# A change to a kernel

A Trainium2 kernel in raw Bass. Each change is traced through the code before it is run; then its result is given, and at the end why.

## The inputs

From the reference program:

~~~python
kernel_name = 'mk_flamingo_gated_d1_seqx_r2_f8ad22'
~~~

The reference program's inputs, by name, type and shape:

~~~text
x: float32 [2, 2048, 512]
ctx_1024: float32 [2, 77, 512]
g_xattn: float32 [1]
g_ffn: float32 [1]
L0_xattn_Wq: float32 [512, 512]
L0_xattn_bq: float32 [512]
L0_xattn_Wk: float32 [512, 512]
L0_xattn_bk: float32 [512]
L0_xattn_Wv: float32 [512, 512]
L0_xattn_bv: float32 [512]
L0_ffn_router_gate: float32 [512, 8]
L0_ffn_gate_w: float32 [8, 512, 2048]
L0_ffn_up_w: float32 [8, 512, 2048]
L0_ffn_down_w: float32 [8, 2048, 512]
~~~

## The kernel

This version passes the check below. Parts that the changes do not touch are left out, as marked.

~~~python
import concourse.bass as bass
from concourse import mybir
from contextlib import ExitStack
f32 = mybir.dt.float32
f32r = mybir.dt.float32r
bf16 = mybir.dt.bfloat16
i32 = mybir.dt.int32
ALU = mybir.AluOpType
ACT = mybir.ActivationFunctionType
AX = mybir.AxisListType
P = 128
B, S, H = 2, 2048, 512
T = B * S
KV = 77
E = 8
TOPK = 2
I = 2048
CAP = int(1.25 * ((T * TOPK + E - 1) // E))
HC = H // P
NT = T // P
GT = 4
NG = NT // GT
ST = CAP // P
DROPPED = 1 << 20
EPS = 1e-5
IC = 256
NI = IC // P
NCH = I // IC
BLOCKS = [(0, 512), (512, 512), (1024, 256)]
UNITS = NI * len(BLOCKS)
XPREP = 3
TAIL = 1024
PIECE = 8
NP = NT // PIECE
GATHERS_EARLY = 4
AHEAD = 2
def flamingo_layer(nc, x, ctx_in, g_xattn, g_ffn, Wq, bq, Wk, bk, Wv, bv, router, gate_w, up_w, down_w, out):
    xn2_rows = nc.dram_tensor("xn2_rows", (T, H), f32, kind="Internal").ap()
    x_v = x.rearrange("b (t p) h -> p (b t) h", p=P)
    out_v = out[0:T, :].rearrange("(t p) h -> p t h", p=P)
    xn2_v = xn2_rows.rearrange("(t p) h -> p t h", p=P)
    def row(v):
        return v.rearrange("(a n) -> a n", a=1)
    whole = ExitStack()
    with whole:
        def keeper(ctx):
            def sb(name, shape, dt=f32):
                return ctx.enter_context(nc.sbuf_tensor(name, shape, dt))
            def pb(name, shape, dt=f32):
                return ctx.enter_context(nc.psum_tensor(name, shape, dt))
            def sem(name):
                return ctx.enter_context(nc.semaphore(name))
            return sb, pb, sem
        sb, pb, sem = keeper(whole)
        waited = {name: sem(f"waited_{name}") for name in ("pool", "dve", "pe")}
        def wait_alone(eng, s, value):
            name = {nc.gpsimd.engine: "pool", nc.vector.engine: "dve", nc.tensor.engine: "pe"}[eng.engine]
            eng.wait_ge(s, value)
            eng.sem_inc(waited[name], 1)
        ident = sb("ident", [P, P])
        ffn_tanh = sb("ffn_tanh", [P, 1])
        gather_row = sb("gather_row", [P, (E + AHEAD) * ST], i32)
        scatter_row = sb("scatter_row", [P, (E + AHEAD) * ST], i32)
        slot_gate = sb("slot_gate", [P, (E + AHEAD) * ST])
        n_kept = sb("n_kept", [P, E], i32)
        pos = sb("pos", [P, (E + AHEAD) * NT])
        low = sb("low", [P, (E + AHEAD) * NT])
        gate_head = sb("gate_head", [P, (E + AHEAD) * NT], f32r)
        gate_rest = sb("gate_rest", [P, (E + AHEAD) * NT])
        token = sb("token", [P, NT])
        slot_no = sb("slot_no", [P, P])
        tile_edge = sb("tile_edge", [P, ST + 1])
# ... lines 73 to 81 left out
        MARKS, READS = 7, 6
        def mark_piece(e, c, number, hot, facts, buffers=1):
            dve = nc.vector
            grid = [P, PIECE, ST]
            edges = [P, PIECE, ST + 1]
            at = e * NT + c * PIECE
            if not isinstance(number, int) or number >= buffers:
                dve.wait_ge(tallied, number + (2 - buffers))
            if not isinstance(number, int) or number > 0:
                dve.wait_ge(marked, number * MARKS)
            dve.tensor_tensor(hot[:, :, :], slot_no[:, :].unsqueeze(1).to_broadcast([P, PIECE, P]),
                              low[:, bass.ds(at, PIECE)].unsqueeze(2).to_broadcast([P, PIECE, P]),
                              ALU.is_equal).then_inc(marked, 1)
            dve.tensor_tensor(at_least[:, :, :], pos[:, bass.ds(at, PIECE)].unsqueeze(2).to_broadcast(edges),
                              tile_edge[:, :].unsqueeze(1).to_broadcast(edges), ALU.is_ge).then_inc(marked, 1)
            dve.wait_ge(marked, number * MARKS + 2)
            dve.tensor_tensor(in_tile[:, :, :], at_least[:, :, 0:ST], at_least[:, :, 1:ST + 1], ALU.subtract)\
               .then_inc(marked, 1)
            dve.wait_ge(marked, number * MARKS + 3)
            for n, fact in enumerate((token[:, bass.ds(c * PIECE, PIECE)],
                                      gate_head[:, bass.ds(at, PIECE)].bitcast(f32),
                                      gate_rest[:, bass.ds(at, PIECE)])):
                dve.tensor_tensor(facts[:, :, :, n], in_tile[:, :, :], fact.unsqueeze(2).to_broadcast(grid),
                                  ALU.mult).then_inc(marked, 1)
            dve.tensor_copy(facts[:, :, :, 3], in_tile[:, :, :]).then_inc(marked, 1)
        def tally_marks(bank, c, hot, facts, tallied):
            for t in range(PIECE):
                last = nc.tensor.matmul(bank[:, bass.ds(c * (ST * 4), ST * 4)], hot[:, t, :],
                                        facts[:, t, :, :].rearrange("p a c -> p (a c)"),
                                        start=(t == 0), stop=(t == PIECE - 1))
            last.then_inc(tallied, 1)
        def tally_piece(bank, c, number, hot, facts):
            nc.tensor.wait_ge(marked, number * MARKS + MARKS)
            tally_marks(bank, c, hot, facts, tallied)
        def read_table(bank, e, number):
            dve = nc.vector
            at = bass.ds(e * ST, ST)
            if isinstance(number, int) and number == 0:
                dve.wait_ge(tallied, NP + 1)
            elif isinstance(number, int) and number == 1:
                dve.wait_ge(tallied_1, NP)
            else:
                dve.wait_ge(tallied, number * NP + 1)
            if not isinstance(number, int) or number > 0:
                dve.wait_ge(table_read, number * READS)
            dve.tensor_reduce(fact[:, :, :].rearrange("p a c -> p (a c)"),
                              bank[:, 0:NP * ST * 4].rearrange("p (n f) -> p f n", n=NP), AX.X, ALU.add)\
               .then_inc(table_read, 1)
            dve.wait_ge(table_read, number * READS + 1)
            dve.tensor_copy(gather_row[:, at], fact[:, :, 0]).then_inc(table_read, 1)
            dve.tensor_tensor(spare[:, :], fact[:, :, 3], trash_row[:, :], ALU.mult).then_inc(table_read, 1)
            dve.tensor_tensor(slot_gate[:, at], fact[:, :, 1], fact[:, :, 2], ALU.add).then_inc(table_read, 1)
            dve.wait_ge(table_read, number * READS + 3)
            dve.tensor_tensor(spare[:, :], trash_row[:, :], spare[:, :], ALU.subtract).then_inc(table_read, 1)
            dve.wait_ge(table_read, number * READS + 5)
            dve.tensor_tensor(scatter_row[:, at], fact[:, :, 0], spare[:, :], ALU.add).then_inc(table_read, 1)
        y = sb("y", [P, ST, H])
        first_row_in = [sem(f"first_row_in{t}") for t in range(ST)]
        def gather_first(t):
            nc.gpsimd.indirect_dma_start(y[:, t, :], None, xn2_rows,
                                         bass.IndirectOffsetOnAxis(ap=gather_row[:, t:t + 1], axis=0))\
              .then_inc(first_row_in[t], 16)
        w_raw = [sb(f"w_raw{c}", [P, 1024]) for c in range(3)]
        w_loaded = [sem(f"w_loaded{c}") for c in range(3)]
        def load_part(eng, e, c, part):
            if part < 2:
                src = (gate_w, up_w)[part][bass.ds(e, 1), :, bass.ds(c * IC, IC)].rearrange("a (k p) i -> p (a k) i", p=P)
                dst = w_raw[part][:, :].rearrange("p (k i) -> p k i", k=HC)
            else:
                src = down_w[bass.ds(e, 1), bass.ds(c * IC, IC), :].rearrange("a (k p) h -> p (a k) h", p=P)
                dst = w_raw[part][:, :].rearrange("p (k h) -> p k h", k=NI)
            eng.dma_start(dst, src).then_inc(w_loaded[part], 16)
        routing = whole.enter_context(ExitStack())
        sb, pb, sem = keeper(routing)
        logits = sb("logits", [P, NT, E])
        with ExitStack() as ctx:
            sb, pb, sem = keeper(ctx)
            XS = 4
# ... lines 160 to 165 left out
            def pair(name, shape):
                return [sb(f"{name}_{n}", shape) for n in range(2)]
# ... lines 168 to 173 left out
            half = sb("half", [P, GT])
# ... lines 175 to 185 left out
            KT = sb("KT", [P, HC, B * KV])
# ... lines 187 to 221 left out
            STEPS = NG + 4
            CTX_T, BQ_T, K_T = 0, B, B + 1
            WQ_T = K_T + HC
            BQ_K = WQ_T + HC
            A_ = BQ_K + 1
            V_ = A_ + HC
            ring = [op[0], op[1], sc[0].rearrange("p a n -> p (a n)"), sc[1].rearrange("p a n -> p (a n)")]
            def bank(i, cols, rows=P):
                return ring[i % 4][0:rows, 0:cols]
            def all_of(g):
                return (g + 1) * GT
# ... lines 233 to 273 left out
                def norm(g, mv, mv_done, veps, veps_done, negmean, rstd, rstd_done, shift, shift_done):
                    n = g % 2
                    pool.wait_ge(mv_done, all_of(g))
                    pool.tensor_scalar(veps[n][:, :], mv[n][:, :, 1], EPS, None, ALU.add).then_inc(veps_done, 1)
                    pool.tensor_scalar(negmean[n][:, :], mv[n][:, :, 0], -1.0, None, ALU.mult).then_inc(veps_done, 1)
                    pool.wait_ge(veps_done, 2 * g + 2)
                    pool.tensor_tensor(rstd[n][:, :], veps[n][:, :], half[:, :], ALU.pow).then_inc(rstd_done, 1)
                    pool.wait_ge(rstd_done, g + 1)
                    pool.tensor_tensor(shift[n][:, :], negmean[n][:, :], rstd[n][:, :], ALU.mult).then_inc(shift_done, 1)
# ... lines 283 to 289 left out
                def copy_out(i, dst, src):
                    dve.wait_ge(made, i + 1)
                    nc.vector.tensor_copy(dst, src).then_inc(copied_dve, 1)
                def statistics(g, src, stats, stats_done, mv, mv_done):
                    n = g % 2
                    for j in range(GT):
                        nc.vector.bn_stats(stats[n][:, j, :], src[:, j, :]).then_inc(stats_done, 1)
                    for j in range(GT):
                        dve.wait_ge(stats_done, g * GT + j + 1)
                        nc.vector.bn_aggr(mv[n][:, j, :], stats[n][:, j, :]).then_inc(mv_done, 1)
                def residual(g):
                    n = g % 2
                    dve.wait_ge(exp_done, all_of(g))
                    nc.vector.reciprocal(rsum[n][:, :], esum[n][:, :]).then_inc(rsum_done, 1)
                    dve.wait_ge(rsum_done, g + 1)
                    if g >= 2:
                        dve.wait_ge(x1_stored[n], 16 * (g // 2))
                        dve.wait_ge(xn2_ready, all_of(g - 2))
                    for j in range(GT):
                        dve.wait_ge(attn_done, g * GT + j + 1)
                        nc.vector.scalar_tensor_tensor(x1[n][:, j, :], op[j % 2][:, :], rsum[n][:, j:j + 1],
                                                       xg[g % XS][:, j, :], ALU.mult, ALU.add).then_inc(x1_done, 1)
# ... lines 312 to 361 left out
                def normalise(g, src, shift, shift_done, rstd, dst, ready):
                    act.wait_ge(shift_done, g + 1)
                    for j in range(GT):
                        nc.scalar.activation(dst[:, j, :], src[:, j, :], ACT.Identity, bias=shift[g % 2][:, j:j + 1],
                                             scale=rstd[g % 2][:, j:j + 1]).then_inc(ready, 1)
                def copy_out(i, dst, src):
                    act.wait_ge(made, i + 1)
                    nc.scalar.activation(dst, src, ACT.Copy).then_inc(copied_act, 1)
# ... lines 370 to 421 left out
                def copied(i):
                    pe.wait_ge(copied_dve if i % 2 else copied_act, i // 2 + 1)
                def free(i):
                    if i >= 4:
                        copied(i - 4)
# ... lines 427 to 468 left out
                def transpose(src, j, s):
                    for k in range(HC):
                        last = nc.tensor.transpose(tp[j % 2][:, k, :], src[:, j, k * P:(k + 1) * P], ident[:, :])
                    last.then_inc(s, 1)
                def scores(g, j):
                    batch = g // (NG // B)
                    keys = slice(batch * KV, (batch + 1) * KV)
                    pe.wait_ge(xnT_ready, g * GT + j + 1)
                    for k in range(HC):
                        nc.tensor.matmul(sc[g % 2][:, j, 0:KV], xnT[:, j, k, :], A_s[:, k, keys], start=(k == 0), stop=False)
                    nc.tensor.matmul(sc[g % 2][:, j, 0:KV], ones[0:1, 0:P], bqK[0:1, keys], start=False, stop=True)\
                      .then_inc(scores_done, 1)
                def attend(g, j):
                    pe.wait_ge(exT_ready, g + 1)
                    if g or j >= 2:
                        pe.wait_ge(x1_done, g * GT + j - 1)
                    nc.tensor.matmul(op[j % 2][:, :], exT[:, j, :], V_s[:, g // (NG // B), :], start=True, stop=True)\
                      .then_inc(attn_done, 1)
                def values():
                    pe.wait_ge(v_in, 16)
                    for b in range(B):
                        free(V_ + b)
                        dst = bank(V_ + b, H, KV)
                        for k in range(HC):
                            nc.tensor.matmul(dst, ctxT[:, k, b * KV:(b + 1) * KV], Wv_s[:, k, :],
                                             start=(k == 0), stop=False)
                        nc.tensor.matmul(dst, ones[0:1, 0:KV], bias_s[0:1, 2, :], start=False, stop=True)\
                          .then_inc(made, 1)
# ... lines 497 to 552 left out
        with ExitStack() as ctx:
            sb, pb, sem = keeper(ctx)
            TE = [P, NT, E]
# ... lines 556 to 578 left out
            before = sb("before", [P, P], bf16)
# ... lines 580 to 597 left out
            facts_1 = sb("facts_1", [P, NT, ST, 4], f32r)
            at_least_1 = sb("at_least_1", [P, NT, ST + 1])
            in_tile_1 = sb("in_tile_1", [P, NT, ST])
            one = sb("one", [P, 1])
            apart_done, hot_1_done = sem("apart_done"), sem("hot_1_done")
            at_least_1_done, facts_1_done = sem("at_least_1_done"), sem("facts_1_done")
            marks_ready = sem("marks_ready")
            within = pb("within", [P, 2, E, NT])[:, 0, :, :]
            totals = pb("totals", [P, 2, E, NT])[:, 0, :, :]
            table = [pb(f"table{n}", [P, 512]) for n in range(2)]
            consts = sem("consts")
            exp_in, exp_out = sem("exp_in"), sem("exp_out")
            step = sem("step")
# ... lines 611 to 615 left out
            N_CONSTS = 15
            BITS = 30
            @block.gpsimd
            def _(pool):
# ... lines 620 to 624 left out
                pool.iota(order[:, :], [[-1, E]], base=E, channel_multiplier=0,
                          allow_small_or_imprecise_dtypes=True).then_inc(consts, 1)
                pool.iota(token[:, :], [[P, NT]], base=0, channel_multiplier=1,
                          allow_small_or_imprecise_dtypes=True).then_inc(consts, 1)
                pool.iota(slot_no[:, :], [[1, P]], base=0, channel_multiplier=0,
                          allow_small_or_imprecise_dtypes=True).then_inc(consts, 1)
                pool.iota(tile_edge[:, :], [[P, ST + 1]], base=0, channel_multiplier=0,
                          allow_small_or_imprecise_dtypes=True).then_inc(consts, 1)
                pool.iota(trash_row[:, :], [[P, ST]], base=T, channel_multiplier=1,
                          allow_small_or_imprecise_dtypes=True).then_inc(consts, 1)
                pool.memset(one[:, :], 1.0).then_inc(consts, 1)
                for n in range(2):
                    pool.memset(scan[n][:, :, 0:16], 0.0).then_inc(consts, 1)
                past = slice(E * NT, (E + AHEAD) * NT)
                pool.memset(pos[:, past], float(DROPPED)).then_inc(consts, 1)
                pool.memset(low[:, past], 0.0).then_inc(consts, 1)
                pool.memset(gate_head[:, past].bitcast(f32), 0.0).then_inc(consts, 1)
# ... lines 642 to 647 left out
                for n, fact in enumerate((token[:, :], gate_head[:, NT:2 * NT].bitcast(f32), gate_rest[:, NT:2 * NT])):
                    pool.tensor_tensor(facts_1[:, :, :, n], in_tile_1[:, :, :],
                                       fact.unsqueeze(2).to_broadcast([P, NT, ST]), ALU.mult).then_inc(facts_1_done, 1)
                pool.tensor_copy(facts_1[:, :, :, 3], in_tile_1[:, :, :]).then_inc(facts_1_done, 1)
                pool.wait_ge(table_read, READS)
                for t in range(GATHERS_EARLY):
                    gather_first(t)
            @block.scalar
            def _(act):
                act.wait_ge(exp_in, 1)
                nc.scalar.activation(prob[:, :, :], shifted[:, :, :], ACT.Exp).then_inc(exp_out, 1)
                act.wait_ge(marks_ready, 1)
                act.wait_ge(consts, N_CONSTS)
                for c in range(NP):
                    if c >= 2:
                        act.wait_ge(hot_1_done, c - 1)
                    for t in range(PIECE):
                        at = NT + c * PIECE + t
                        nc.scalar.activation(apart[c % 2][:, t, :], slot_no[:, :], ACT.Square, scale=-1.0,
                                             bias=low[:, at:at + 1]).then_inc(apart_done, 1)
                    act.wait_ge(apart_done, (c + 1) * PIECE)
                    nc.scalar.activation(hot_1[:, c * PIECE:(c + 1) * PIECE, :], apart[c % 2][:, :, :], ACT.Relu,
                                         scale=-1.0, bias=one[:, 0:1]).then_inc(hot_1_done, 1)
            @block.vector
            def _(dve):
                chain = [0]
                def then(ins):
                    ins.then_inc(step, 1)
                    chain[0] += 1
                    dve.wait_ge(step, chain[0])
                def over_e(v):
                    return v.unsqueeze(2).to_broadcast(TE)
# ... lines 680 to 686 left out
                def top(values, best, hot_one):
                    then(nc.vector.tensor_reduce(best, values, AX.X, ALU.max))
                    then(nc.vector.tensor_tensor(tie[:, :, :], values, over_e(best), ALU.is_equal))
                    then(nc.vector.tensor_tensor(tie[:, :, :], tie[:, :, :], order[:, :].unsqueeze(1).to_broadcast(TE), ALU.mult))
                    then(nc.vector.tensor_reduce(pick[:, :], tie[:, :, :], AX.X, ALU.max))
                    then(nc.vector.tensor_tensor(hot_one, tie[:, :, :], over_e(pick[:, :]), ALU.is_equal))
# ... lines 693 to 705 left out
                def running(dst, src):
                    then(nc.vector.tensor_copy(scan[0][:, :, 16:], src))
                    for k in range(5):
                        a, b = scan[k % 2], scan[(k + 1) % 2]
                        then(nc.vector.tensor_tensor(b[:, :, 16:], a[:, :, 16:], a[:, :, 16 - (1 << k):16 + NT - (1 << k)], ALU.add))
                    then(nc.vector.tensor_tensor(dst, scan[1][:, :, 16:], src, ALU.subtract))
# ... lines 712 to 720 left out
                with dve.If(is_crowded == 1):
# ... lines 722 to 725 left out
                    with dve.Fori(0, BITS) as r:
# ... lines 727 to 734 left out
                        dve.wait_ge(trial_counted, r + 1)
                        nc.vector.tensor_reduce(reached[:, :], totals[:, :, :], AX.X, ALU.add).then_inc(step, 1)
                        dve.wait_ge(step, at + 3)
                        nc.vector.tensor_scalar(reached[:, :], reached[:, :], float(CAP), None, ALU.is_ge).then_inc(step, 1)
                        dve.wait_ge(step, at + 4)
                        nc.vector.tensor_tensor(found[:, :], reached[:, :], bit[:, :], ALU.mult).then_inc(step, 1)
                        dve.wait_ge(step, at + 5)
                        nc.vector.tensor_tensor(cut[:, :], cut[:, :], found[:, :], ALU.bitwise_or).then_inc(step, 1)
                        nc.vector.tensor_scalar(bit[:, :], bit[:, :], 1, None, ALU.logical_shift_right).then_inc(step, 1)
                        dve.wait_ge(step, at + 7)
                    chain[0] = base + BITS * 7
# ... lines 746 to 770 left out
                def flat(v):
                    return v.rearrange("p e t -> p (e t)")
# ... lines 773 to 786 left out
                edges = [P, NT, ST + 1]
                nc.vector.tensor_tensor(at_least_1[:, :, :], pos[:, NT:2 * NT].unsqueeze(2).to_broadcast(edges),
                                        tile_edge[:, :].unsqueeze(1).to_broadcast(edges), ALU.is_ge)\
                  .then_inc(at_least_1_done, 1)
                for c in range(NP):
                    mark_piece(0, c, c, hot_of[c % 2], facts_of[c % 2], buffers=2)
                read_table(table[0], 0, 0)
                read_table(table[1], 1, 1)
            @block.tensor
            def _(pe):
                pe.wait_ge(consts, N_CONSTS)
                kept_v = kept[:, :, :].rearrange("p e t -> p (e t)")
                def count():
                    nc.tensor.matmul(totals[:, :, :].rearrange("p e t -> p (e t)"), all_ones[:, :], kept_v, start=True, stop=True)
                    return nc.tensor.matmul(within[:, :, :].rearrange("p e t -> p (e t)"), before[:, :], kept_v, start=True, stop=True)
# ... lines 802 to 819 left out
        with ExitStack() as ctx:
# ... lines 821 to 830 left out
            h_hd = sb("h_hd", [P, NI, CAP], f32r)
            h_rs = sb("h_rs", [P, NI, CAP], f32r)
            silu = sb("silu", [P, 512])
            hfull = sb("hfull", [P, 512])
# ... lines 835 to 847 left out
            gate_done, up_done = sem("gate_done"), sem("up_done")
            tail_gate_done, tail_up_done = sem("tail_gate_done"), sem("tail_up_done")
            tail_down_done = [sem(f"tail_down_done{n}") for n in range(ST - TAIL // P)]
            silu_done, hfull_done, h_head_done, h_split = sem("silu_done"), sem("hfull_done"), sem("h_head_done"), sem("h_split")
            down_done, y_added, y_gated, y_scattered = sem("down_done"), sem("y_added"), sem("y_gated"), sem("y_scattered")
            gate_copied, index_copied = sem("gate_copied"), sem("index_copied")
            y_free = sem("y_free")
            block = ctx.enter_context(nc.Block())
            PAIRS = NCH // 2
            XE = PAIRS * XPREP
            first_banks = [px[:, :, :]] + [b[:, :].rearrange("p (k n) -> p k n", k=HC) for b in py]
            def first_tile(k):
                return (k * 5) // 2
            UNIT = [(c0, w, it) for c0, w in BLOCKS for it in range(NI)]
            MAIN = [u for u in UNIT if u[0] < TAIL]
            TAILS = [u for u in UNIT if u[0] >= TAIL]
            NM, NTL = len(MAIN), len(TAILS)
            MT = TAIL // P
            @block.sync
            def _(sp):
                def fetch(e, c, number):
                    for part in range(3):
                        sp.wait_ge(w_split, number * 3 + (part - 2))
                        load_part(sp, e, c, part)
# ... lines 872 to 881 left out
            def _(pool):
                for t in range(GATHERS_EARLY, ST):
                    gather_first(t)
                def gather_pair(e, k, copies, first=False):
                    for j in range(XPREP):
                        if not first:
                            pool.wait_ge(row_transposed, (e - 1) * XE + k * XPREP + (ST + j - XPREP + 1))
                        pool.tensor_copy(gather_now[:, j:j + 1], gather_row[:, bass.ds(e * ST + first_tile(k) + j, 1)])\
                            .then_inc(index_copied, 1)
                        wait_alone(pool, index_copied, copies + (j + 1))
                        pool.indirect_dma_start(xrow[j][:, :], None, xn2_rows,
                                                bass.IndirectOffsetOnAxis(ap=gather_now[:, j:j + 1], axis=0))\
                            .then_inc(row_in[j], 16)
# ... lines 895 to 897 left out
                def gather_rest(e):
                    with pool.Fori(1, PAIRS) as k:
                        gather_pair(e + 1, k, e * (XE + 1) + k * XPREP)
                def scatter(e, copies):
                    pool.tensor_copy(scatter_now[:, :], scatter_row[:, bass.ds(e * ST, ST)]).then_inc(index_copied, 1)
                    pool.wait_ge(index_copied, copies + 1)
                    for t in range(ST):
                        wait_alone(pool, y_gated, e * ST + (t + 1))
                        pool.indirect_dma_start(out, bass.IndirectOffsetOnAxis(ap=scatter_now[:, t:t + 1], axis=0),
                                                y[:, t, :], None, compute_op=ALU.add).then_inc(y_scattered, 16)
                    pool.wait_ge(y_scattered, e * (ST * 16) + ST * 16)
                    pool.sem_inc(y_free, 1)
# ... lines 910 to 917 left out
            def _(act):
                def split_weights(n, c, loaded):
                    act.wait_ge(w_loaded[c], loaded)
                    nc.scalar.activation(heads[c][n][:, :, :].rearrange("p a b -> p (a b)"), w_raw[c][:, :],
                                         ACT.Copy).then_inc(w_head_done, 1)
                def head_of_rows(par, t, number, bank=px[:, :, :]):
                    act.wait_ge(row_transposed, number)
                    nc.scalar.activation(xT_hd[par][:, :, bass.ds(t * P, P)], bank, ACT.Copy)\
                      .then_inc(xT_head_done, 1)
                def silu_and_head(q, gate_ready, number, c0, width, it):
                    b = q % 2
                    act.wait_ge(*gate_ready)
                    nc.scalar.activation(silu[:, 0:width], pg[b][:, 0:width], ACT.Silu).then_inc(silu_done, 1)
                    act.wait_ge(hfull_done, number + 2)
                    nc.scalar.activation(h_hd[:, it, c0:c0 + width], hfull[:, 0:width], ACT.Copy)\
                      .then_inc(h_head_done, 1)
                for c in range(3):
                    split_weights(0, c, 16)
                for t in range(ST):
                    head_of_rows(0, t, t + 1, first_banks[t % 3])
                with act.Fori(0, E // 2) as p:
                    for par in range(2):
                        e = p * 2 + par
                        with act.Fori(0, PAIRS) as k:
                            m = e * PAIRS + k
                            for w in range(2):
                                u0 = m * (2 * UNITS) + w * UNITS
                                for q, (c0, width, it) in enumerate(UNIT):
                                    if q < NM:
                                        ready = (gate_done, m * (2 * NM) + (w * NM + q + 1))
                                    else:
                                        ready = (tail_gate_done, m * (2 * NTL) + (w * NTL + q - NM + 1))
                                    silu_and_head(q, ready, u0 + (q + 1), c0, width, it)
                                    if q < 3:
                                        split_weights(1 - w, q, m * 32 + (32 + 16 * w))
                                    if w == 0 and q < XPREP:
                                        head_of_rows(1 - par, first_tile(k) + q, m * XPREP + (ST + q + 1))
                        nc.scalar.activation(gate_now[:, :], slot_gate[:, bass.ds(e * ST, ST)], ACT.Copy)\
                          .then_inc(gate_copied, 1)
                        act.wait_ge(gate_copied, e + 1)
                        for t in range(ST):
                            act.wait_ge(y_added, e * (NCH * ST) + ((NCH - 1) * ST + t + 2))
                            nc.scalar.activation(y[:, t, :], y[:, t, :], ACT.Copy, scale=gate_now[:, t:t + 1])\
                              .then_inc(y_gated, 1)
            @block.vector
            def _(dve):
                def rest_of_weights(n, c, number):
                    dve.wait_ge(w_head_done, number)
                    nc.vector.tensor_tensor(rests[c][n][:, :, :].rearrange("p a b -> p (a b)"), w_raw[c][:, :],
                                            heads[c][n][:, :, :].rearrange("p a b -> p (a b)").bitcast(f32),
                                            ALU.subtract).then_inc(w_split, 1)
                def rest_of_rows(par, t, number, bank=px[:, :, :]):
                    dve.wait_ge(xT_head_done, number)
                    nc.vector.tensor_tensor(xT_rs[par][:, :, bass.ds(t * P, P)], bank,
                                            xT_hd[par][:, :, bass.ds(t * P, P)].bitcast(f32), ALU.subtract)\
                      .then_inc(xT_split, 1)
                def product(q, up_ready, number, c0, width, it):
                    dve.wait_ge(*up_ready)
                    dve.wait_ge(silu_done, number)
                    dve.wait_ge(h_split, number)
                    nc.vector.tensor_tensor(hfull[:, 0:width], silu[:, 0:width], pu[q % 2][:, 0:width],
                                            ALU.mult).then_inc(hfull_done, 1)
                def rest_of_h(q, up_ready, number, c0, width, it):
                    dve.wait_ge(h_head_done, number)
                    nc.vector.tensor_tensor(h_rs[:, it, c0:c0 + width], hfull[:, 0:width],
                                            h_hd[:, it, c0:c0 + width].bitcast(f32), ALU.subtract)\
                      .then_inc(h_split, 1)
                dve.sem_inc(y_added, 1)
                dve.sem_inc(hfull_done, 2)
                dve.sem_inc(h_split, 1)
                for c in range(3):
                    rest_of_weights(0, c, c + 1)
                for t in range(ST):
                    rest_of_rows(0, t, t + 1, first_banks[t % 3])
                with dve.Fori(0, E // 2) as p:
                    for par in range(2):
                        e = p * 2 + par
                        with dve.Fori(0, PAIRS) as k:
                            m = e * PAIRS + k
                            for w in range(2):
                                u0 = m * (2 * UNITS) + w * UNITS
                                unit = [(q, (up_done, m * (2 * NM) + (w * NM + q + 1)) if q < NM else
                                         (tail_up_done, m * (2 * NTL) + (w * NTL + q - NM + 1)), u0 + (q + 1)) + u
                                        for q, u in enumerate(UNIT)]
                                for q in range(NM):
                                    product(*unit[q])
                                    if q < NM - 1:
                                        rest_of_h(*unit[q])
                                        rest_of_weights(1 - w, q, m * 6 + (3 * w + 4 + q))
                                    if w == 0 and q < XPREP:
# ... lines 1008 to 1010 left out
                                def sums(anew):
                                    for t in range(ST):
                                        if t < MT:
                                            dve.wait_ge(down_done, m * (2 * MT) + (w * MT + t + 1))
                                        else:
                                            dve.wait_ge(tail_down_done[t - MT], m * 2 + (w + 1))
                                        if anew:
                                            nc.vector.tensor_copy(y[:, t, :], py[t % 2][:, :]).then_inc(y_added, 1)
# ... lines 1019 to 1024 left out
                                if w == 0:
                                    dve.nop()
                                    with dve.If(k == 0):
                                        dve.wait_ge(y_free, e + 1)
                                        sums(True)
                                    with dve.Else():
# ... lines 1031 to 1037 left out
            def _(pe):
                def transpose_rows(rows, bank=px[:, :, :]):
                    for k in range(HC):
                        last = nc.tensor.transpose(bank[:, k, :], rows[:, k * P:(k + 1) * P], ident[:, :])
                    last.then_inc(row_transposed, 1)
                def three_passes(dst, pairs):
                    last = None
                    for n, ((lhd, lrs), (rhd, rrs)) in enumerate(pairs):
                        nc.tensor.matmul(dst, lhd, rhd, start=(n == 0), stop=False)
                        nc.tensor.matmul(dst, lhd, rrs, start=False, stop=False)
                        last = nc.tensor.matmul(dst, lrs, rhd, start=False, stop=(n == len(pairs) - 1))
                    return last
                def gate_and_up(q, w, par, u0, c0, width, it, gate_sem, up_sem):
                    pe.wait_ge(hfull_done, u0 + (q + 1))
                    ic = slice(it * P, (it + 1) * P)
                    for (hd, rs), dst, s in (((wg_hd, wg_rs), pg, gate_sem), ((wu_hd, wu_rs), pu, up_sem)):
                        three_passes(dst[q % 2][:, 0:width],
                                     [((hd[w][:, c, ic], rs[w][:, c, ic]),
                                       (xT_hd[par][:, c, c0:c0 + width], xT_rs[par][:, c, c0:c0 + width]))
                                      for c in range(HC)]).then_inc(s, 1)
                def down(t, w, y0, s):
                    pe.wait_ge(y_added, y0 + max(t, 1))
                    sl = slice(t * P, (t + 1) * P)
                    three_passes(py[t % 2][:, :],
                                 [((h_hd[:, it, sl], h_rs[:, it, sl]), (wd_hd[w][:, it, :], wd_rs[w][:, it, :]))
                                  for it in range(NI)]).then_inc(s, 1)
                for t in range(ST):
                    pe.wait_ge(first_row_in[t], 16)
# ... lines 1066 to 1068 left out
                with pe.Fori(0, E // 2) as p:
                    for par in range(2):
# ... lines 1071 to 1073 left out
                        with pe.Fori(0, PAIRS) as k:
                            m = e * PAIRS + k
                            for w in range(2):
                                u0 = m * (2 * UNITS) + w * UNITS
                                y0 = m * (2 * ST) + w * ST
                                pe.wait_ge(w_split, m * 6 + (3 * w + 3))
                                for q, (c0, width, it) in enumerate(MAIN):
                                    gate_and_up(q, w, par, u0, c0, width, it, gate_done, up_done)
                                    if w == 0 and q < XPREP:
                                        j = q
                                        pe.wait_ge(row_in[j], m * 16 + 16)
                                        pe.wait_ge(xT_split, m * XPREP + (ST + j))
                                        transpose_rows(xrow[j])
                                    if w == 1 and q == 0:
                                        tally_piece(table_bank, k, e * NP + (k + NP), hot, facts)
                                def tail_units(width):
                                    for n, (c0, _, it) in enumerate(TAILS):
                                        gate_and_up(NM + n, w, par, u0, c0, width, it, tail_gate_done, tail_up_done)
                                pe.nop()
                                with pe.If(filled > TAIL + P):
                                    tail_units(2 * P)
                                with pe.Else():
                                    pe.nop()
                                    with pe.If(filled > TAIL):
                                        tail_units(P)
                                    with pe.Else():
                                        pe.sem_inc(tail_gate_done, NTL)
                                        pe.sem_inc(tail_up_done, NTL)
                                    pe.nop()
                                pe.nop()
                                for t in range(MT):
                                    for n, (c0, _) in enumerate(BLOCKS):
                                        if c0 == t * P:
                                            pe.wait_ge(h_split, u0 + (n + 1) * NI + 1)
                                    down(t, w, y0, down_done)
                                pe.nop()
                                with pe.If(filled > TAIL):
                                    pe.wait_ge(h_split, u0 + UNITS + 1)
                                    down(MT, w, y0, tail_down_done[0])
                                with pe.Else():
                                    pe.sem_inc(tail_down_done[0], 1)
                                pe.nop()
                                with pe.If(filled > TAIL + P):
                                    down(MT + 1, w, y0, tail_down_done[1])
# ... lines 1118 to 1120 left out
_INS = ['x', 'ctx_1024', 'g_xattn', 'g_ffn', 'L0_xattn_Wq', 'L0_xattn_bq', 'L0_xattn_Wk', 'L0_xattn_bk',
        'L0_xattn_Wv', 'L0_xattn_bv', 'L0_ffn_router_gate', 'L0_ffn_gate_w', 'L0_ffn_up_w', 'L0_ffn_down_w']
def kernel(**inputs):
# ... lines 1124 to 1129 left out
    for name in _INS:
        a = _np.ascontiguousarray(inputs[name])
        arrays[f"in_{name}_dram"] = a
        args.append(nc.dram_tensor(f"in_{name}_dram", a.shape, _mybir.dt.from_np(a.dtype), kind="ExternalInput").ap())
    args.append(nc.dram_tensor("out_dram", (T + CAP, H), _mybir.dt.float32, kind="ExternalOutput").ap())
# ... lines 1135 to 1138 left out
~~~

## The check

Each version is built for the chip and then run in the instruction-level simulator with its race detector on. The run must end, and the outputs must be finite and agree with the reference within bounds. A version can fail by a data race, a semaphore race, a deadlock, NaN or inf, wrong values, a read of memory that it has not written, or a refusal by the build. The simulator fills memory that was never written with NaN and refuses most reads of bytes that still belong to an earlier tile.

## Change 1, to the kernel above

~~~diff
--- before.py
+++ after.py
@@ -30,6 +30,8 @@
 UNITS = NI * len(BLOCKS)
 XPREP = 3
 TAIL = 1024
+STEP = 32
+LEAST = 384
 PIECE = 8
 NP = NT // PIECE
 GATHERS_EARLY = 4
@@ -52,9 +54,10 @@
                 return ctx.enter_context(nc.semaphore(name))
             return sb, pb, sem
         sb, pb, sem = keeper(whole)
-        waited = {name: sem(f"waited_{name}") for name in ("pool", "dve", "pe")}
+        waited = {name: sem(f"waited_{name}") for name in ("pool", "dve", "pe", "act")}
         def wait_alone(eng, s, value):
-            name = {nc.gpsimd.engine: "pool", nc.vector.engine: "dve", nc.tensor.engine: "pe"}[eng.engine]
+            name = {nc.gpsimd.engine: "pool", nc.vector.engine: "dve", nc.tensor.engine: "pe",
+                    nc.scalar.engine: "act"}[eng.engine]
             eng.wait_ge(s, value)
             eng.sem_inc(waited[name], 1)
         ident = sb("ident", [P, P])
@@ -63,6 +66,7 @@
         scatter_row = sb("scatter_row", [P, (E + AHEAD) * ST], i32)
         slot_gate = sb("slot_gate", [P, (E + AHEAD) * ST])
         n_kept = sb("n_kept", [P, E], i32)
+        tail_at = sb("tail_at", [P, E], i32)
         pos = sb("pos", [P, (E + AHEAD) * NT])
         low = sb("low", [P, (E + AHEAD) * NT])
         gate_head = sb("gate_head", [P, (E + AHEAD) * NT], f32r)
@@ -601,6 +605,9 @@
             one = sb("one", [P, 1])
             apart_done, hot_1_done = sem("apart_done"), sem("hot_1_done")
             at_least_1_done, facts_1_done = sem("at_least_1_done"), sem("facts_1_done")
+            rounded_i = sb("rounded_i", [P, E], i32)
+            rounded = sb("rounded", [P, E])
+            has_tail = sb("has_tail", [P, E])
             marks_ready = sem("marks_ready")
             within = pb("within", [P, 2, E, NT])[:, 0, :, :]
             totals = pb("totals", [P, 2, E, NT])[:, 0, :, :]
@@ -790,6 +797,13 @@
                   .then_inc(at_least_1_done, 1)
                 for c in range(NP):
                     mark_piece(0, c, c, hot_of[c % 2], facts_of[c % 2], buffers=2)
+                then(nc.vector.tensor_scalar(rounded_i[:, :], scan[1][:, :, 16 + NT - 1], float(STEP - 1), None, ALU.add))
+                then(nc.vector.tensor_scalar(rounded_i[:, :], rounded_i[:, :], 4096 - STEP, None, ALU.bitwise_and))
+                then(nc.vector.tensor_copy(rounded[:, :], rounded_i[:, :]))
+                then(nc.vector.tensor_scalar(has_tail[:, :], scan[1][:, :, 16 + NT - 1], float(TAIL), None, ALU.is_gt))
+                then(nc.vector.tensor_scalar(rounded[:, :], rounded[:, :], float(CAP), None, ALU.subtract))
+                then(nc.vector.tensor_tensor(rounded[:, :], rounded[:, :], has_tail[:, :], ALU.mult))
+                then(nc.vector.tensor_scalar(tail_at[:, :], rounded[:, :], float(TAIL), None, ALU.add))
                 read_table(table[0], 0, 0)
                 read_table(table[1], 1, 1)
             @block.tensor
@@ -851,7 +865,7 @@
             silu_done, hfull_done, h_head_done, h_split = sem("silu_done"), sem("hfull_done"), sem("h_head_done"), sem("h_split")
             down_done, y_added, y_gated, y_scattered = sem("down_done"), sem("y_added"), sem("y_gated"), sem("y_scattered")
             gate_copied, index_copied = sem("gate_copied"), sem("index_copied")
-            y_free = sem("y_free")
+            y_free, h_cleared = sem("y_free"), sem("h_cleared")
             block = ctx.enter_context(nc.Block())
             PAIRS = NCH // 2
             XE = PAIRS * XPREP
@@ -928,8 +942,8 @@
                     b = q % 2
                     act.wait_ge(*gate_ready)
                     nc.scalar.activation(silu[:, 0:width], pg[b][:, 0:width], ACT.Silu).then_inc(silu_done, 1)
-                    act.wait_ge(hfull_done, number + 2)
-                    nc.scalar.activation(h_hd[:, it, c0:c0 + width], hfull[:, 0:width], ACT.Copy)\
+                    wait_alone(act, hfull_done, number + 2)
+                    nc.scalar.activation(h_hd[:, it, bass.ds(c0, width)], hfull[:, 0:width], ACT.Copy)\
                       .then_inc(h_head_done, 1)
                 for c in range(3):
                     split_weights(0, c, 16)
@@ -938,6 +952,7 @@
                 with act.Fori(0, E // 2) as p:
                     for par in range(2):
                         e = p * 2 + par
+                        third = act.value_load(tail_at[0:1, bass.ds(e, 1)], min_val=TAIL + STEP - 2 * P, max_val=TAIL)
                         with act.Fori(0, PAIRS) as k:
                             m = e * PAIRS + k
                             for w in range(2):
@@ -947,7 +962,7 @@
                                         ready = (gate_done, m * (2 * NM) + (w * NM + q + 1))
                                     else:
                                         ready = (tail_gate_done, m * (2 * NTL) + (w * NTL + q - NM + 1))
-                                    silu_and_head(q, ready, u0 + (q + 1), c0, width, it)
+                                    silu_and_head(q, ready, u0 + (q + 1), third if q >= NM else c0, width, it)
                                     if q < 3:
                                         split_weights(1 - w, q, m * 32 + (32 + 16 * w))
                                     if w == 0 and q < XPREP:
@@ -979,12 +994,15 @@
                                             ALU.mult).then_inc(hfull_done, 1)
                 def rest_of_h(q, up_ready, number, c0, width, it):
                     dve.wait_ge(h_head_done, number)
-                    nc.vector.tensor_tensor(h_rs[:, it, c0:c0 + width], hfull[:, 0:width],
-                                            h_hd[:, it, c0:c0 + width].bitcast(f32), ALU.subtract)\
+                    nc.vector.tensor_tensor(h_rs[:, it, bass.ds(c0, width)], hfull[:, 0:width],
+                                            h_hd[:, it, bass.ds(c0, width)].bitcast(f32), ALU.subtract)\
                       .then_inc(h_split, 1)
                 dve.sem_inc(y_added, 1)
                 dve.sem_inc(hfull_done, 2)
                 dve.sem_inc(h_split, 1)
+                for h in (h_hd, h_rs):
+                    nc.vector.memset(h[:, :, TAIL:CAP].bitcast(f32), 0.0).then_inc(h_cleared, 1)
+                dve.wait_ge(h_cleared, 2)
                 for c in range(3):
                     rest_of_weights(0, c, c + 1)
                 for t in range(ST):
@@ -992,13 +1010,15 @@
                 with dve.Fori(0, E // 2) as p:
                     for par in range(2):
                         e = p * 2 + par
+                        third = dve.value_load(tail_at[0:1, bass.ds(e, 1)], min_val=TAIL + STEP - 2 * P, max_val=TAIL)
                         with dve.Fori(0, PAIRS) as k:
                             m = e * PAIRS + k
                             for w in range(2):
                                 u0 = m * (2 * UNITS) + w * UNITS
                                 unit = [(q, (up_done, m * (2 * NM) + (w * NM + q + 1)) if q < NM else
-                                         (tail_up_done, m * (2 * NTL) + (w * NTL + q - NM + 1)), u0 + (q + 1)) + u
-                                        for q, u in enumerate(UNIT)]
+                                         (tail_up_done, m * (2 * NTL) + (w * NTL + q - NM + 1)), u0 + (q + 1),
+                                         third if q >= NM else c0, width, it)
+                                        for q, (c0, width, it) in enumerate(UNIT)]
                                 for q in range(NM):
                                     product(*unit[q])
                                     if q < NM - 1:
@@ -1077,38 +1097,53 @@
                                 u0 = m * (2 * UNITS) + w * UNITS
                                 y0 = m * (2 * ST) + w * ST
                                 pe.wait_ge(w_split, m * 6 + (3 * w + 3))
-                                for q, (c0, width, it) in enumerate(MAIN):
-                                    gate_and_up(q, w, par, u0, c0, width, it, gate_done, up_done)
-                                    if w == 0 and q < XPREP:
-                                        j = q
+                                def next_rows(j):
+                                    if w == 0 and j < XPREP:
                                         pe.wait_ge(row_in[j], m * 16 + 16)
                                         pe.wait_ge(xT_split, m * XPREP + (ST + j))
                                         transpose_rows(xrow[j])
+                                def unit(q, c0, width, tail=False):
+                                    it = UNIT[q][2]
+                                    gate_and_up(q, w, par, u0, c0, width, it, *((tail_gate_done, tail_up_done) if tail
+                                                                               else (gate_done, up_done)))
+                                for q in range(NI):
+                                    unit(q, *BLOCKS[0])
+                                    next_rows(q)
                                     if w == 1 and q == 0:
                                         tally_piece(table_bank, k, e * NP + (k + NP), hot, facts)
-                                def tail_units(width):
-                                    for n, (c0, _, it) in enumerate(TAILS):
-                                        gate_and_up(NM + n, w, par, u0, c0, width, it, tail_gate_done, tail_up_done)
-                                pe.nop()
-                                with pe.If(filled > TAIL + P):
-                                    tail_units(2 * P)
-                                with pe.Else():
-                                    pe.nop()
-                                    with pe.If(filled > TAIL):
-                                        tail_units(P)
-                                    with pe.Else():
+                                def second_and_third(slots):
+                                    start = BLOCKS[1][0]
+                                    third = slots - 2 * P if slots > TAIL else slots
+                                    for q in range(NI, 2 * NI):
+                                        unit(q, start, third - start)
+                                        next_rows(q)
+                                    for q in range(2 * NI, 3 * NI):
+                                        if slots > TAIL:
+                                            unit(q, third, 2 * P, tail=True)
+                                    if slots <= TAIL:
                                         pe.sem_inc(tail_gate_done, NTL)
                                         pe.sem_inc(tail_up_done, NTL)
+                                def by_tokens(choices):
+                                    if len(choices) == 1:
+                                        second_and_third(choices[0])
+                                        return
+                                    half = len(choices) // 2
                                     pe.nop()
-                                pe.nop()
+                                    with pe.If(filled > choices[half - 1]):
+                                        by_tokens(choices[half:])
+                                    with pe.Else():
+                                        by_tokens(choices[:half])
+                                    pe.nop()
+                                by_tokens(list(range(BLOCKS[1][0] + LEAST, CAP + 1, STEP)))
                                 for t in range(MT):
                                     for n, (c0, _) in enumerate(BLOCKS):
                                         if c0 == t * P:
                                             pe.wait_ge(h_split, u0 + (n + 1) * NI + 1)
+                                    if t == MT - 2:
+                                        pe.wait_ge(h_split, u0 + UNITS + 1)
                                     down(t, w, y0, down_done)
                                 pe.nop()
                                 with pe.If(filled > TAIL):
-                                    pe.wait_ge(h_split, u0 + UNITS + 1)
                                     down(MT, w, y0, tail_down_done[0])
                                 with pe.Else():
                                     pe.sem_inc(tail_down_done[0], 1)
~~~

### Trace

1. Hunks in order.
   - Constants `STEP = 32`, `LEAST = 384`.
   - `waited` gains "act", one more semaphore, and `wait_alone` accepts the scalar engine.
   - `tail_at` [P, E] i32 is added for the whole kernel.
   - `rounded_i`, `rounded` and `has_tail`, 32 bytes a partition each, are added in the routing scope.
   - Seven `then(...)` instructions on the vector engine fill `tail_at` from `scan[1][:, :, 16 + NT - 1]`.
   - Semaphore `h_cleared` is added.
   - ACT: the wait before the `h_hd` write becomes `wait_alone`; the column offset of units q >= NM becomes the register `third`.
   - DVE: `h_rs` and `h_hd` are addressed with `bass.ds(c0, width)`; two memsets of columns TAIL:CAP; `third` is loaded.
   - PE: block 1 gets a variable width, block 2 a variable start, chosen by a tree of `If`s. The wait on all of `h_split` moves from before `down(MT)` to t == MT - 2.

2. Numbers: T = 4096, CAP = 1280, ST = 10, NI = 2, UNITS = 6, NM = 4, NTL = 2, MT = 8. `UNIT` q = 0,1 is block 0, q = 2,3 block 1, q = 4,5 the tail.

3. `tail_at` arithmetic. A count of 1025: 1025 + 31 = 1056, and 4096 - 32 = 0xFE0 keeps 1056; `has_tail` 1; 1056 - 1280 = -224; plus 1024 gives 800. Count 1280: 1311 masks to 1280, difference 0, result 1024. Count 1000: `has_tail` 0 gives 1024. The declared range is 1024 + 32 - 256 = 800 to 1024, so both ends fit, and 1024 + 256 = 1280 stays within `h_hd`.

4. Are the operands legal? The first `tensor_scalar` reads fp32 and writes i32 with integer values far below 2^24, exact in fp32. The `bitwise_and` has i32 in and out with an integer immediate; the Trainium skill's page on DVE scalar operands says raw-bit ops are exact and an immediate is a raw pattern. The copy back to fp32 is exact. Each step is followed by its wait on `step` through `then`, so every same-engine read after write is ordered.

5. Is `scan[1]` the count? `running` goes k = 0..4, and k = 4 writes `scan[(4 + 1) % 2]` = `scan[1]`, read at once by `dst = scan[1] - src`; its last column is the sum over all 32 tiles. `mark_piece` does not touch it. Which `src` the last call takes and how `n_kept` is made stand in lines left out (773 to 786). A count above 1280 would break the range, but the cut on CAP is there to prevent that; positions come from this same scan.

6. Does the PE choose the same start? `list(range(896, 1281, 32))` has 13 entries, 896 to 1280. At each node `filled > choices[half - 1]` takes the upper part, so the leaf is the smallest entry not below `filled`. filled 1025: 1056, `third` = 800, block 1 covers 512..800 with width 288, the tail 800..1056. filled 1152: 1152, third 896. filled 1280: third 1024, width 512. filled 900: slots 928, width 416, no tail. ACT and DVE have 800, 896, 1024 and 1024. They agree, and all filled columns are covered.

7. ACT and DVE still handle block 1 with width 512 while PE wrote perhaps 288. Does unit q = 2 read unwritten PSUM in `pg[0][:, 288:512]`? Unit q = 0 of the same w wrote `pg[0]` and `pu[0]` 512 wide, q = 1 wrote `pg[1]` and `pu[1]`. `start=True` clears bits only; the Trainium skill's PSUM page says bytes not written keep their old data and stay readable. In the no-tail case q = 4 reads 256 columns of `pg[0]`, of which q = 2 wrote at least 384. The data are stale but finite.

8. Those stale columns of `h` at 800..1024 must be overwritten by the tail. Is write q = 2 ordered before write q = 4 on ACT? The initial increments are `hfull_done` 2 and `h_split` 1. `product` of unit n waits `h_split` >= n, that is n - 1 finished `rest_of_h`, each of which waited `h_head_done`. ACT's head of unit n waits `hfull_done` >= n + 2. So head n - 1 finished, then rest n - 1, then product n, then head n. The `h_rs` writes have the same chain. The overlap is ordered by semaphores, not by queue order alone.

9. PE reads of `h`. t = 0 waits u0 + 3, t = 4 waits u0 + 5 and reads 512..768 over t = 4,5. The tail starts at 800 at the earliest; tile 6 begins at 768. At t = 6, `pe.wait_ge(h_split, u0 + UNITS + 1)` means all six units are split. Tiles 4 and 5 are disjoint from any concurrent tail write. Tiles 8 and 9 come later on PE, so the removed wait is covered.

10. Can the earlier wait deadlock? It needs DVE's `rest_of_h` of q = 3, 4, 5 without any result of `down(6)`. The place of these calls lies in lines left out (1008 to 1010, 1019 to 1024). `down(t)` waits `y_added` >= y0 + max(t, 1), with one initial increment, so `down(5)` needs four sums. If the tail calls stand before `sums` or early in its loop (t up to 5), DVE gets `down_done` for t = 0..5 and reaches them. A place at t = 6 or later would hang. This stays open, with some weight. On ACT the tail units follow q = 3 directly and depend only on `tail_gate_done` and `hfull_done`.

11. Tail tile 8 with slots 1056: `down(8)` reads `h` 1024..1152, of which 1056..1152 may never have been written by a unit. The memsets `h[:, :, TAIL:CAP].bitcast(f32)` write it on both tensors, and `dve.wait_ge(h_cleared, 2)` precedes every product, hence every ACT write and, through `h_split`, every PE read. Columns 0..1024 are written by blocks 0 and 1 at full width. Rows past `filled` are finite and are scaled by slot gates that come out of `read_table` as 0, then scattered to trash rows.

12. Next `w`: unit 0 overwrites `h`. Its `gate_done` comes from a PE matmul issued after every `down`, and the Trainium skill's TensorE page says matmuls complete in program order. So ACT's first write follows the last read.

13. Semaphore totals per w in each leaf: four on `gate_done` and `up_done`, two on the tail ones, either by matmuls or by `sem_inc(..., NTL)`. `next_rows` runs for j = 0, 1 before the tree and for j = 2 in every leaf (q = 3 does nothing), so three transposes for w == 0 as before. `tally_piece` runs once, at w == 1 and q == 0. `pe.sem_inc` may fire before unit 3 ends, yet ACT reaches q = 4 only after waiting on q = 3, and reads `pg[0]`, whose next writer waits for product q = 4.

14. `third` is loaded after the routing scope's `tail_at` write, which `then` completed before `read_table`; the routing scope's `nc.Block()` ends between them. Dynamic `bass.ds` with a bitcast already appears in `rest_of_rows` on DVE, and dynamic offsets in `head_of_rows` on ACT. `wait_alone(act, ...)` keeps the wait and adds an increment that nothing waits on.

15. Space grows by 128 bytes a partition at most in one scope, so no sum is needed. The tile position rules are untouched, since `third` shifts only free columns.

16. Weighing: the riskiest access is the tail's write over 800..1024, which is closed by `dve.wait_ge(h_split, number)` in `product` and by the PE wait at t == MT - 2. What remains are the place of the tail calls in DVE's unseen lines and the agreement of `scan[1]` with `n_kept`. No printed line leads to a fault, so a pass is the forecast, with a hang as the next likeliest result.

Verdict before the run: it passes the check (chance of passing: 80 in 100).

### Result

The version passed the check.

## Why change 1 passed

A near version read memory that it had not written, or went out of bounds:

~~~text
RuntimeError: Attempt to read data for sbuf tensor h_hd (id: 163) accessed memory that's potentially conflicting with
  - A_s (line 50, 
~~~

From that version to this one:

~~~diff
--- before.py
+++ after.py
@@ -55,7 +55,8 @@
             return sb, pb, sem
         sb, pb, sem = keeper(whole)
-        waited = {name: sem(f"waited_{name}") for name in ("pool", "dve", "pe")}
+        waited = {name: sem(f"waited_{name}") for name in ("pool", "dve", "pe", "act")}
         def wait_alone(eng, s, value):
-            name = {nc.gpsimd.engine: "pool", nc.vector.engine: "dve", nc.tensor.engine: "pe"}[eng.engine]
+            name = {nc.gpsimd.engine: "pool", nc.vector.engine: "dve", nc.tensor.engine: "pe",
+                    nc.scalar.engine: "act"}[eng.engine]
             eng.wait_ge(s, value)
             eng.sem_inc(waited[name], 1)
@@ -865,5 +866,5 @@
             down_done, y_added, y_gated, y_scattered = sem("down_done"), sem("y_added"), sem("y_gated"), sem("y_scattered")
             gate_copied, index_copied = sem("gate_copied"), sem("index_copied")
-            y_free = sem("y_free")
+            y_free, h_cleared = sem("y_free"), sem("h_cleared")
             block = ctx.enter_context(nc.Block())
             PAIRS = NCH // 2
@@ -942,5 +943,5 @@
                     act.wait_ge(*gate_ready)
                     nc.scalar.activation(silu[:, 0:width], pg[b][:, 0:width], ACT.Silu).then_inc(silu_done, 1)
-                    act.wait_ge(hfull_done, number + 2)
+                    wait_alone(act, hfull_done, number + 2)
                     nc.scalar.activation(h_hd[:, it, bass.ds(c0, width)], hfull[:, 0:width], ACT.Copy)\
                       .then_inc(h_head_done, 1)
@@ -1000,4 +1001,7 @@
                 dve.sem_inc(hfull_done, 2)
                 dve.sem_inc(h_split, 1)
+                for h in (h_hd, h_rs):
+                    nc.vector.memset(h[:, :, TAIL:CAP].bitcast(f32), 0.0).then_inc(h_cleared, 1)
+                dve.wait_ge(h_cleared, 2)
                 for c in range(3):
                     rest_of_weights(0, c, c + 1)
~~~

The easiest place to break is the read of `h_hd` and `h_rs` past the last slot computed. With slots = 1056 the tail starts at 1056 - 256 = 800 and writes 800..1056, but `down(MT)` under `filled > TAIL` reads all of tile 8, columns 1024..1152. No unit has then written 1056..1152 in the first pass.

What keeps it right is the memset of `h[:, :, TAIL:CAP].bitcast(f32)` for both tensors, followed by `dve.wait_ge(h_cleared, 2)`. Every `product` comes after that wait on the vector engine, ACT writes `h_hd` only after `hfull_done`, and PE reads only after `h_split`. Blocks 0 and 1 write 0..1024 at full width.

The near version has no memset, and its message reports a read of `h_hd` "potentially conflicting with" `A_s`, a tensor that `scores` reads in the attention scope, which ends before the expert scope opens. The printed part of the message names no instruction. In the printed code, `down` on tile 8 or 9 is the only read of `h_hd` that can pass the columns written by a unit. The other difference, `wait_alone` on ACT, keeps the same wait and writes no data; it was not run alone. The deciding rule is the check's own: the simulator refuses most reads of bytes that still belong to an earlier tile, and it refused this read of `h_hd`.

On a chip. No chip run of this version is shown, and a pass in the simulator leaves that open.

The trace in hindsight. Step 11 decided it: it found that 1056..1152 "may never have been written by a unit" and closed this with the two memsets and `h_cleared`, which the near version lacks. Step 16 ranks the 800..1024 overlap as riskiest instead, while the near run failed on a read of `h_hd` and lacked the memsets of step 11; the message gives no columns. Step 5 (the last `running` call and `n_kept`) and step 10 (the place of the tail calls) rested on left-out lines; the pass settles both for the inputs of this run, in the simulator.

To carry over. When a change narrows or shifts the columns written to a buffer but its reader still takes whole 128-column tiles, compare the last column written with the last column read, and find the line that fills the gap before the first read.
